# A change to a kernel

A Trainium2 kernel in Tile. Each change is traced through the code before it is run; then its result is given, and at the end why.

## The inputs

From the reference program:

~~~python
kernel_name = 'mk_adj_ffn_d2_adj_256_032f1b'
~~~

The reference program's inputs, by name, type and shape:

~~~text
x: float32 [128, 64, 256]
adj: int32 [128, 64, 64]
L0_gnn_W: float32 [256, 256]
L0_gnn_a: float32 [512, 1]
L0_ffn_router_w: float32 [8, 256]
L0_ffn_w1: float32 [8, 256, 256]
L0_ffn_b1: float32 [8, 256]
L0_ffn_w2: float32 [8, 256, 256]
L0_ffn_b2: float32 [8, 256]
L1_gnn_W: float32 [256, 256]
L1_gnn_a: float32 [512, 1]
L1_ffn_Wg: float32 [256, 8]
L1_ffn_bg: float32 [8]
L1_ffn_bias: float32 [8]
L1_ffn_W1: float32 [8, 256, 512]
L1_ffn_b1: float32 [8, 512]
L1_ffn_W2: float32 [8, 512, 256]
L1_ffn_b2: float32 [8, 256]
~~~

## The kernel

This version passes the check below.

~~~python
from contextlib import ExitStack
import concourse.bass as bass
import concourse.tile as tile
from concourse import mybir
from concourse.masks import make_identity, make_upper_triangular
from concourse._compat import with_exitstack
F32 = mybir.dt.float32
I32 = mybir.dt.int32
AF = mybir.ActivationFunctionType
ALU = mybir.AluOpType
AX = mybir.AxisListType
SP = mybir.EngineType.SP
ORDERED = {SP, mybir.EngineType.PE, mybir.EngineType.DVE, mybir.EngineType.Activation}
P = 128
NG = 64
D = 256
KD = D // P
E = 8
TT = 4
TB = TT * P
NEG_BIG = 9000000000000000.0
LN_EPS = 1e-5
ALPHA = 0.2
SL = 256
ST = SL // P
ROW = [D + 2, D + 4]
META = D
@with_exitstack
def adj_ffn_kernel(
    ctx: ExitStack,
    tc: tile.TileContext,
    x: bass.AP,
    adj: bass.AP,
    gnn_w: list,
    gnn_a: list,
    router: list,
    w1: list,
    b1: list,
    w2: list,
    b2: list,
    bg: bass.AP,
    gbias: bass.AP,
    out: bass.AP,
):
    nc = tc.nc
    N = x.shape[0]
    NT = N // P
    NB = N // TB
    CUT = NB // 2 + 1
    CAP = N + 2 * SL
    SB = 2 * TB // SL
    FIRST = 3
    LAG = 2
    SF = SB * LAG + E - 1
    KS = (2 * LAG + 2) * SB // 2
    HC = [w.shape[2] // P for w in w1]
    O2 = [KD * h * P for h in HC]
    OB2 = [o + h * D for o, h in zip(O2, HC)]
    OB1 = [o + D for o in OB2]
    WC = [o + h for o, h in zip(OB1, HC)]
    const = ctx.enter_context(tc.tile_pool(name="const", bufs=1))
    work = ctx.enter_context(tc.tile_pool(name="work", bufs=3))
    small = ctx.enter_context(tc.tile_pool(name="small", bufs=2))
    slot = ctx.enter_context(tc.tile_pool(name="slot", bufs=2))
    ps_c = ctx.enter_context(tc.tile_pool(name="ps_c", bufs=2, space=bass.MemoryType.PSUM))
    ps_s = ctx.enter_context(tc.tile_pool(name="ps_s", bufs=1, space=bass.MemoryType.PSUM))
    x_t = x.rearrange("(b t p) d -> b p t d", t=TT, p=P)
    adj_t = adj.rearrange("(b t p) j -> b p t j", t=TT, p=P)
    out_t = out.rearrange("(b t p) d -> b p t d", t=TT, p=P)
    def dram(name, shape):
        return nc.dram_tensor(name, shape, F32, kind="Internal").ap()
    lists = [dram(f"lists{l}", (E * CAP + E * SL, ROW[l])) for l in range(2)]
    bcat = [dram(f"bcat{l}", (E, P, D + HC[l])) for l in range(2)]
    mid = dram("mid", (N, D))
    res = [dram(f"res{i}", (2 * N, D)) for i in range(2)]
    mid_t = mid.rearrange("(b t p) d -> b p t d", t=TT, p=P)
    res_t = [r.rearrange("(b t p k) d -> b p t (k d)", t=TT, p=P, k=2) for r in res]
    sums_t = [mid_t, out_t]
    def part(b):
        return int(b >= CUT)
    ctx.enter_context(tc.manual_schedule(engines=ORDERED))
    ident = const.tile([P, P], F32, name="ident")
    make_identity(nc, ident)
    imod = const.tile([P, NG], F32, name="imod")
    nc.gpsimd.tensor_tensor(imod, ident[:, 0:NG], ident[:, NG : 2 * NG], ALU.add)
    same = const.tile([P, P], F32, name="same")
    nc.gpsimd.memset(same, 0.0)
    for g in range(2):
        r = slice(g * NG, (g + 1) * NG)
        nc.gpsimd.memset(same[r, r], 1.0)
    nhalf = const.tile([P, TT], F32, name="nhalf")
    nc.gpsimd.memset(nhalf, -0.5)
    before = const.tile([P, P], F32, name="before")
    make_upper_triangular(nc, before, 1.0, diag=False)
    ones = const.tile([P, P], F32, name="ones")
    nc.gpsimd.memset(ones, 1.0)
    order = const.tile([P, E], F32, name="order")
    eidx = const.tile([P, E + 1], F32, name="eidx")
    start = const.tile([P, E], F32, name="start")
    upto = const.tile([P, E, E], F32, name="upto")
    nc.gpsimd.memset(upto, 0.0)
    for e in range(E):
        nc.gpsimd.memset(order[:, e : e + 1], float(E - e))
        nc.gpsimd.memset(eidx[:, e : e + 1], float(e))
        nc.gpsimd.memset(start[:, e : e + 1], float(e * CAP))
        nc.gpsimd.memset(upto[:, e, 0 : e + 1], 1.0)
    nc.gpsimd.memset(eidx[:, E : E + 1], float(E))
    pad = const.tile([P, ST, ROW[1]], F32, name="pad")
    nc.gpsimd.memset(pad, 0.0)
    nc.gpsimd.memset(pad[:, :, META : META + 1], float(2 * N))
    nc.gpsimd.memset(pad[:, :, META + 1 : META + 2], -1.0)
    pT_bd = [const.tile([P, TT, P], F32, name=f"pT_bd{i}") for i in range(3)]
    for t in pT_bd:
        nc.gpsimd.memset(t, 0.0)
    gw, av = [], []
    def load_gw(l):
        gw.append(const.tile([P, KD, D + 2], F32, name=f"gw{l}"))
        av.append(const.tile([P, KD, 2], F32, name=f"av{l}"))
        nc.sync.dma_start(
            out=gw[l][:, :, 0:D], in_=gnn_w[l].rearrange("(k p) f -> p k f", p=P)
        )
        nc.sync.dma_start(out=av[l], in_=gnn_a[l])
    def make_gw(l):
        wt = work.tile([P, KD, D], F32, tag="xt", name=f"wt{l}", bufs=2)
        for o in range(KD):
            pt = ps_c.tile([P, D], F32, tag="a", name=f"pwt{l}_{o}")
            for k in range(KD):
                nc.tensor.transpose(
                    pt[:, k * P : (k + 1) * P], gw[l][:, k, o * P : (o + 1) * P], ident
                )
            nc.scalar.copy(wt[:, o, :], pt)
        for k in range(KD):
            pa = ps_c.tile([P, 2], F32, tag="a", name=f"pa{l}_{k}")
            for o in range(KD):
                nc.tensor.matmul(
                    pa,
                    lhsT=wt[:, o, k * P : (k + 1) * P],
                    rhs=av[l][:, o, :],
                    start=(o == 0),
                    stop=(o == KD - 1),
                )
            nc.scalar.copy(gw[l][:, k, D : D + 2], pa)
    rw = [const.tile([P, KD, E], F32, name=f"rw{l}") for l in range(2)]
    gb2 = const.tile([P, 2, E], F32, name="gb2")
    def load_router():
        for l in range(2):
            nc.sync.dma_start(out=rw[l], in_=router[l].rearrange("(k p) e -> p k e", p=P))
        nc.sync.dma_start(out=gb2[:, 0, :], in_=bg.partition_broadcast(P))
        nc.sync.dma_start(out=gb2[:, 1, :], in_=gbias.partition_broadcast(P))
    def counted(name, shape, pattern, base, mult):
        ti = work.tile(shape, I32, tag="ee", name=f"{name}_i")
        nc.gpsimd.iota(ti, pattern=pattern, base=base, channel_multiplier=mult)
        t = const.tile(shape, F32, name=name)
        nc.vector.tensor_copy(t, ti)
        return t
    def gather_biases(l):
        tb = work.tile([P, E, D + HC[l]], F32, tag="yb", name=f"tb{l}", bufs=2)
        nc.sync.dma_start(
            out=tb[:, :, 0:D],
            in_=b2[l].rearrange("e d -> (e d)").partition_broadcast(P).rearrange(
                "p (e d) -> p e d", e=E
            ),
        )
        nc.sync.dma_start(out=tb[:, :, D : D + HC[l]], in_=b1[l])
        if l == 0:
            nc.vector.tensor_scalar(tb[:, :, 0:D], tb[:, :, 0:D], -2.0, None, ALU.add)
        return tb
    def put_biases(l, tb):
        nc.sync.dma_start(out=bcat[l].rearrange("e p d -> p e d"), in_=tb)
    def ln_stats(xb, name):
        st = small.tile([P, TT, 6], F32, tag="st", name=f"st_{name}")
        mv = small.tile([P, TT, 2], F32, tag="mv", name=f"mv_{name}", bufs=4)
        for t in range(TT):
            nc.vector.bn_stats(st[:, t, :], xb[:, t, :])
            nc.vector.bn_aggr(mv[:, t, :], st[:, t, :])
        ve = small.tile([P, TT], F32, tag="ve", name=f"ve_{name}")
        nc.vector.tensor_scalar(ve, mv[:, :, 1], LN_EPS, None, ALU.add)
        rs = small.tile([P, TT], F32, tag="rs", name=f"rs_{name}", bufs=4)
        nc.gpsimd.tensor_tensor(rs, ve, nhalf, ALU.pow)
        return mv, rs
    def ln_apply(xb, stats, outs, name):
        mv, rs = stats
        nb = small.tile([P, TT], F32, tag="nb", name=f"nb_{name}", bufs=4)
        nc.vector.scalar_tensor_tensor(nb, mv[:, :, 0], -1.0, rs, ALU.mult, ALU.mult)
        for t in range(TT):
            nc.scalar.activation(
                outs(t), xb[:, t, :], AF.Identity, bias=nb[:, t : t + 1], scale=rs[:, t : t + 1]
            )
        return nb
    def transposed(src, tag, ptag, name, both):
        xt = work.tile([P, KD, TB], F32, tag=tag, name=f"xt_{name}", bufs=2)
        for k in range(KD):
            pt = ps_c.tile([P, TB], F32, tag=ptag, name=f"pt_{name}_{k}")
            for t in range(TT):
                nc.tensor.transpose(
                    pt[:, t * P : (t + 1) * P], src[:, t, k * P : (k + 1) * P], ident
                )
            if k % 2 == 0 and not both:
                nc.vector.tensor_copy(xt[:, k, :], pt)
            else:
                nc.scalar.copy(xt[:, k, :], pt)
        return xt
    def attend(l, b, blk):
        name = f"g{l}_{b}"
        xs, yb, ai = blk["in"]
        if l > 0:
            for t in range(TT):
                for k in range(2):
                    nc.vector.scalar_tensor_tensor(
                        xs[:, t, :],
                        yb[:, t, k * D : (k + 1) * D],
                        cs[:, b * TT + t, k : k + 1],
                        xs[:, t, :],
                        ALU.mult,
                        ALU.add,
                    )
        yield
        stats = ln_stats(xs, name)
        m = work.tile([P, TT, NG], F32, tag="cap", name=f"cap_{name}")
        nc.gpsimd.tensor_scalar(m, ai, 0.0, -NEG_BIG, ALU.is_le, ALU.mult)
        yield
        xn = work.tile([P, TT, D], F32, tag="xn", name=f"xn_{name}", bufs=2)
        ln_apply(xs, stats, lambda t: xn[:, t, :], name)
        yield
        xt = transposed(xn, "xt", "a", name, l == 0 and b < FIRST)
        yield
        wh = work.tile([P, TT, D + 2], F32, tag="wh", name=f"wh_{name}")
        for t in range(TT):
            pw = ps_c.tile([P, D + 2], F32, tag="a", name=f"pw_{name}_{t}")
            for k in range(KD):
                nc.tensor.matmul(
                    pw,
                    lhsT=xt[:, k, t * P : (t + 1) * P],
                    rhs=gw[l][:, k, :],
                    start=(k == 0),
                    stop=(k == KD - 1),
                )
            nc.scalar.copy(wh[:, t, :], pw)
        yield
        sm2 = work.tile([P, TT, NG], F32, tag="sm2", name=f"sm2_{name}")
        nc.vector.tensor_tensor(
            sm2,
            imod.unsqueeze(1).to_broadcast([P, TT, NG]),
            wh[:, :, D + 1 : D + 2].to_broadcast([P, TT, NG]),
            ALU.mult,
        )
        yield
        pe = ps_c.tile([P, TT, NG], F32, tag="a", name=f"pe_{name}")
        nc.tensor.matmul(pe, lhsT=same, rhs=sm2, start=True, stop=False)
        nc.tensor.matmul(
            pe,
            lhsT=ident,
            rhs=wh[:, :, D : D + 1].to_broadcast([P, TT, NG]),
            start=False,
            stop=True,
        )
        ee = work.tile([P, TT, NG], F32, tag="ee", name=f"ee_{name}")
        if l == 1:
            nc.scalar.copy(ee, pe)
            nc.vector.scalar_tensor_tensor(ee, ee, ALPHA, ee, ALU.mult, ALU.max)
            nc.vector.tensor_tensor(ee, ee, m, ALU.add)
        else:
            nc.vector.tensor_tensor(ee, pe, m, ALU.add)
        mx = small.tile([P, TT], F32, tag="emx", name=f"emx_{name}")
        nc.vector.tensor_reduce(mx, ee, AX.X, ALU.max, negate=True)
        sm = small.tile([P, TT], F32, tag="esm", name=f"esm_{name}")
        for t in range(TT):
            nc.scalar.activation(
                ee[:, t, :], ee[:, t, :], AF.Exp, bias=mx[:, t : t + 1],
                accum_out=sm[:, t : t + 1],
            )
        yield
        rc = small.tile([P, TT], F32, tag="erc", name=f"erc_{name}")
        nc.vector.reciprocal(rc, sm)
        nc.vector.tensor_tensor(ee, ee, rc.unsqueeze(2).to_broadcast([P, TT, NG]), ALU.mult)
        yield
        pp = ps_c.tile([NG, TT, P], F32, tag="a", name=f"pp_{name}")
        for t in range(TT):
            nc.tensor.transpose(pp[:, t, :], ee[:, t, :], ident)
        pT = pT_bd[(NB * l + b) % 3]
        nc.vector.tensor_copy(pT[0:NG, :, 0:NG], pp[:, :, 0:NG])
        nc.scalar.copy(pT[NG:P, :, NG:P], pp[:, :, NG:P])
        yield
        po, ex = [], []
        for h in range(TT // 2):
            po.append(ps_c.tile([P, 2, D], F32, tag="a", name=f"po_{name}_{h}"))
            for j in range(2):
                nc.tensor.matmul(
                    po[h][:, j, :],
                    lhsT=pT[:, 2 * h + j, :],
                    rhs=wh[:, 2 * h + j, 0:D],
                    start=True,
                    stop=True,
                )
            ex.append(work.tile([P, 2, D], F32, tag="ex", name=f"ex_{name}_{h}"))
            nc.scalar.activation(ex[h], po[h], AF.Exp)
        yield
        xb = work.tile([P, TT, D], F32, tag="xb", name=f"xb_{name}")
        blk["xb"] = xb
        rs = [slice(2 * h, 2 * h + 2) for h in range(TT // 2)]
        for h, r in enumerate(rs):
            nc.vector.scalar_tensor_tensor(xb[:, r, :], po[h], 0.0, xs[:, r, :], ALU.max, ALU.add)
        yield
        for h, r in enumerate(rs):
            nc.vector.scalar_tensor_tensor(
                xb[:, r, :], ex[h], 1.0, xb[:, r, :], ALU.min, ALU.add
            )
    def largest(lg, name):
        mx = small.tile([P, TT], F32, tag="mx", name=f"mx_{name}", bufs=4)
        nc.vector.tensor_reduce(mx, lg, AX.X, ALU.max)
        eq = small.tile([P, TT, E], F32, tag="eq", name=f"eq_{name}")
        nc.vector.tensor_tensor(
            eq, lg, mx.unsqueeze(2).to_broadcast([P, TT, E]), ALU.is_equal
        )
        nc.vector.tensor_tensor(
            eq, eq, order.unsqueeze(1).to_broadcast([P, TT, E]), ALU.mult
        )
        mo = small.tile([P, TT], F32, tag="mo", name=f"mo_{name}", bufs=4)
        nc.vector.tensor_reduce(mo, eq, AX.X, ALU.max)
        oh = small.tile([P, TT, E], F32, tag="oh", name=f"oh_{name}", bufs=4)
        nc.vector.tensor_tensor(
            oh, eq, mo.unsqueeze(2).to_broadcast([P, TT, E]), ALU.is_equal
        )
        return mx, mo, oh
    cs = const.tile([P, NT, 2], F32, name="cs")
    base = [start, start]
    done = [None, None]
    written = [[], []]
    filled = [[], []]
    summed = []
    def unordered(group, ins, keep=()):
        tc.declare_no_dep(
            ins.ins, group=group, keep=[i.ins for i in keep], reason="different rows"
        )
        tc.add_to_no_dep_group(group, ins.ins)
    def route(l, b, blk):
        name = f"r{l}_{b}"
        xb = blk["xb"]
        stats = ln_stats(xb, name)
        yield
        tn = work.tile([P, TT, ROW[1]], F32, tag="tn", name=f"tn_{name}")
        nb = ln_apply(xb, stats, lambda t: tn[:, t, 0:D], name)
        if l == 0:
            rs1 = small.tile([P, TT], F32, tag="rs1", name=f"rs1_{name}")
            nc.vector.tensor_scalar(rs1, stats[1], 1.0, None, ALU.add)
        yield
        tT = transposed(tn, "tT", "r", name, l == 0 and b < FIRST)
        yield
        pl = ps_c.tile([P, TT, E], F32, tag="r", name=f"pl_{name}")
        for t in range(TT):
            for k in range(KD):
                nc.tensor.matmul(
                    pl[:, t, :],
                    lhsT=tT[:, k, t * P : (t + 1) * P],
                    rhs=rw[l][:, k, :],
                    start=(k == 0),
                    stop=(k == KD - 1),
                )
        lg = small.tile([P, TT, E], F32, tag="lg", name=f"lg_{name}")
        if l == 0:
            nc.vector.tensor_copy(lg, pl)
        else:
            nc.vector.tensor_tensor(lg, pl, gb2[:, 0:1, :].to_broadcast([P, TT, E]), ALU.add)
            nc.vector.tensor_tensor(lg, lg, gb2[:, 1:2, :].to_broadcast([P, TT, E]), ALU.add)
        m1, o1, oh1 = largest(lg, f"{name}a")
        if l == 0:
            for t in range(TT):
                nc.scalar.activation(
                    xb[:, t, :], xb[:, t, :], AF.Identity, bias=nb[:, t : t + 1],
                    scale=rs1[:, t : t + 1],
                )
        ins = nc.gpsimd.dma_start(out=sums_t[l][b], in_=xb)
        if l == 1:
            unordered("sums", ins)
            summed.append(ins)
        yield
        l2 = small.tile([P, TT, E], F32, tag="l2", name=f"l2_{name}")
        nc.vector.scalar_tensor_tensor(l2, oh1, -1e30, lg, ALU.mult, ALU.add)
        m2, o2, oh2 = largest(l2, f"{name}b")
        mm = small.tile([P, TT, E], F32, tag="mm", name=f"mm_{name}")
        nc.vector.tensor_tensor(mm, oh1, oh2, ALU.add)
        q = small.tile([P, TT], F32, tag="q", name=f"q_{name}")
        nc.vector.tensor_tensor(q, m2, m1, ALU.subtract)
        yield
        nc.scalar.activation(q, q, AF.Exp)
        yield
        r = slice(b * TT, (b + 1) * TT)
        c1 = small.tile([P, TT], F32, tag="c1", name=f"c1_{name}")
        nc.vector.tensor_scalar(c1, q, 1.0, None, ALU.add)
        nc.vector.tensor_scalar(
            tn[:, :, META + 1 : META + 2], o1.unsqueeze(2), -1.0, float(E), ALU.mult, ALU.add
        )
        if l == 0:
            nc.vector.tensor_copy(tn[:, :, META : META + 1], token2[:, r].unsqueeze(2))
            w1st, w2nd, less = cs[:, r, 0:1], cs[:, r, 1:2], 0.0
        else:
            nc.vector.tensor_copy(tn[:, :, META : META + 1], token[:, r].unsqueeze(2))
            w1st, w2nd, less = tn[:, :, META + 2 : META + 3], tn[:, :, META + 3 : META + 4], 1.0
        nc.vector.reciprocal(w1st, c1.unsqueeze(2))
        nc.vector.scalar_tensor_tensor(
            w2nd, q.unsqueeze(2), less, w1st, ALU.subtract, ALU.mult
        )
        yield
        pn = ps_c.tile([P, 2, TT * E], F32, tag="r", name=f"pn_{name}")
        mf = mm.rearrange("p t e -> p (t e)")
        nc.tensor.matmul(pn[:, 0, :], lhsT=before, rhs=mf, start=True, stop=True)
        nc.tensor.matmul(pn[:, 1, :], lhsT=ones, rhs=mf, start=True, stop=True)
        at = small.tile([P, TT + 1, E], F32, tag="at", name=f"at_{name}", bufs=3)
        nc.vector.tensor_copy(at[:, 0, :], base[l])
        for t in range(TT):
            nc.vector.tensor_tensor(
                at[:, t + 1, :], at[:, t, :], pn[:, 1, t * E : (t + 1) * E], ALU.add
            )
        base[l] = at[:, TT, :]
        ps = small.tile([P, TT, E], F32, tag="ps", name=f"ps_{name}")
        nc.vector.tensor_tensor(
            ps, pn[:, 0, :].rearrange("p (t e) -> p t e", e=E), at[:, 0:TT, :], ALU.add
        )
        pos = small.tile([P, 2, TT], F32, tag="pos", name=f"pos_{name}")
        for k, oh in enumerate((oh1, oh2)):
            nc.vector.tensor_tensor(oh, oh, ps, ALU.mult)
            nc.vector.tensor_reduce(pos[:, k, :], oh, AX.X, ALU.add)
        ix = small.tile([P, 2, TT], I32, tag="ix", name=f"ix_{name}")
        nc.vector.tensor_copy(ix, pos)
        yield
        wr = []
        for t in range(TT):
            for k in range(2):
                ins = nc.gpsimd.indirect_dma_start(
                    out=lists[l],
                    out_offset=bass.IndirectOffsetOnAxis(ap=ix[:, k, t : t + 1], axis=0),
                    in_=tn[:, t, 0 : ROW[l]],
                    in_offset=None,
                )
                unordered(f"lists{l}", ins, keep=filled[l])
                wr.append(ins)
        written[l].append(wr)
        yield
        if b - (CUT if b >= CUT and l == 0 else 0) >= LAG:
            slots.take(l, b, SB, plan(l, f"p{l}_{b}", SB, False))
        if b == NB - 1 or (l == 0 and b == CUT - 1):
            fill_up(l, b)
            slots.take(l, b, SF, plan(l, f"p{l}_{b}r", SF, True), True)
    def fill_up(l, b):
        bi = small.tile([P, E], I32, tag="bi", name=f"bi{l}_{b}")
        nc.vector.tensor_copy(bi, base[l])
        wr = []
        for e in range(E):
            r = nc.values_load(
                bi[0:1, e : e + 1], engines=[SP], min_val=0, max_val=E * CAP - SL,
                skip_runtime_bounds_check_because="a list ends within its room",
            )
            ins = nc.sync.dma_start(
                out=lists[l][bass.ds(r, SL), :].rearrange("(t p) d -> p t d", p=P),
                in_=pad[:, :, 0 : ROW[l]],
            )
            unordered(f"lists{l}", ins)
            wr.append(ins)
        written[l].append(wr)
        filled[l].extend(wr)
    def plan(l, name, n, last):
        if done[l] is None:
            du = small.tile([P, E + 1], F32, tag="du", name=f"du_{name}", bufs=3)
            nc.vector.tensor_scalar(du, eidx, float(CAP // SL), None, ALU.mult)
            done[l] = du
        lf = small.tile([P, E], F32, tag="lf", name=f"lf_{name}")
        nc.vector.scalar_tensor_tensor(lf, done[l][:, 0:E], -float(SL), base[l], ALU.mult, ALU.add)
        gt = small.tile([P, E, KS], F32, tag="gt", name=f"gt_{name}")
        if not last:
            nc.vector.tensor_scalar(lf, lf, float(SL - 1), None, ALU.subtract)
        nc.vector.tensor_tensor(
            gt,
            lf.unsqueeze(2).to_broadcast([P, E, KS]),
            steps.unsqueeze(1).to_broadcast([P, E, KS]),
            ALU.is_gt,
        )
        ns = small.tile([P, E], F32, tag="ns", name=f"ns_{name}")
        nc.vector.tensor_reduce(ns, gt, AX.X, ALU.add)
        cu = small.tile([P, E, E], F32, tag="cu", name=f"cu_{name}")
        nc.vector.tensor_tensor(cu, upto, ns.unsqueeze(1).to_broadcast([P, E, E]), ALU.mult)
        cum = small.tile([P, E], F32, tag="cum", name=f"cum_{name}")
        nc.vector.tensor_reduce(cum, cu, AX.X, ALU.add)
        ge = small.tile([P, SF, E + 1], F32, tag="ge", name=f"ge_{name}")
        nc.vector.tensor_tensor(
            ge[:, 0:n, 0:E],
            cum.unsqueeze(1).to_broadcast([P, n, E]),
            snum[:, 0:n].unsqueeze(2).to_broadcast([P, n, E]),
            ALU.is_le,
        )
        es = small.tile([P, SF], F32, tag="es", name=f"es_{name}", bufs=5)
        nc.vector.tensor_reduce(es[:, 0:n], ge[:, 0:n, 0:E], AX.X, ALU.add)
        pv = small.tile([P, E + 1], F32, tag="pv", name=f"pv_{name}")
        nc.vector.tensor_tensor(pv[:, 0:E], cum, ns, ALU.subtract)
        nc.vector.tensor_scalar(pv[:, E : E + 1], eidx[:, 0:1], float(SB * LAG), None, ALU.add)
        w = small.tile([P, E + 1], F32, tag="w", name=f"w_{name}")
        nc.vector.tensor_tensor(w, done[l], pv, ALU.subtract)
        nc.vector.tensor_tensor(
            ge[:, 0:n, :],
            eidx.unsqueeze(1).to_broadcast([P, n, E + 1]),
            es[:, 0:n].unsqueeze(2).to_broadcast([P, n, E + 1]),
            ALU.is_equal,
        )
        nc.vector.tensor_tensor(
            ge[:, 0:n, :], ge[:, 0:n, :], w.unsqueeze(1).to_broadcast([P, n, E + 1]), ALU.mult
        )
        us = small.tile([P, SF], F32, tag="us", name=f"us_{name}")
        nc.vector.tensor_reduce(us[:, 0:n], ge[:, 0:n, :], AX.X, ALU.add)
        tab = small.tile([P, 2, SF], I32, tag="tab", name=f"tab_{name}", bufs=5)
        nc.vector.tensor_tensor(tab[:, 0, 0:n], us[:, 0:n], snum[:, 0:n], ALU.add)
        nc.vector.tensor_scalar(tab[:, 1, 0:n], es[:, 0:n], float(E - 1), None, ALU.min)
        if last:
            tk = ns
        else:
            tk = small.tile([P, E], F32, tag="tk", name=f"tk_{name}")
            nc.vector.tensor_scalar(tk, pv[:, 0:E], -1.0, float(n), ALU.mult, ALU.add)
            nc.vector.scalar_tensor_tensor(tk, tk, 0.0, ns, ALU.max, ALU.min)
        du = small.tile([P, E + 1], F32, tag="du", name=f"du2_{name}", bufs=3)
        nc.vector.tensor_copy(du[:, E : E + 1], done[l][:, E : E + 1])
        nc.vector.tensor_tensor(du[:, 0:E], done[l][:, 0:E], tk, ALU.add)
        done[l] = du
        if last:
            at = small.tile([P, E], F32, tag="bu", name=f"bu_{name}")
            nc.vector.tensor_scalar(at, du[:, 0:E], float(SL), None, ALU.mult)
            base[l] = at
        return es, tab, sum(written[l], [])
    def fetch(l, name, s, tab, filled):
        u = nc.values_load(
            tab[0:1, 0, s : s + 1], engines=[SP], min_val=0, max_val=(E * CAP + E * SL) // SL - 1,
            skip_runtime_bounds_check_because="the plan's units are within the lists",
        )
        xg = slot.tile([P, ST, ROW[1]], F32, tag="xg", name=f"xg_{name}", bufs=8)
        ins = nc.sync.dma_start(
            out=xg[:, :, 0 : ROW[l]],
            in_=lists[l][bass.ds(u * SL, SL), :].rearrange("(t p) d -> p t d", p=P),
        )
        unordered(f"lists{l}", ins, keep=filled)
        return xg
    class Slots:
        def __init__(self):
            self.all = []
            self.nf = self.nw = self.nx = self.nh = self.ny = 0
            self.limit = 0
            self.ready = None
            self.last = []
        def take(self, l, b, n, plan, rest=False):
            es, tab, ins = plan
            for s in range(n):
                self.all.append(
                    {"l": l, "s": s, "es": es, "tab": tab, "filled": ins,
                     "part": part(b), "sums": list(summed), "rest": rest}
                )
        def fetch(self):
            self.limit = self.nf
            while self.nf < min(len(self.all), self.ny + 8):
                sl = self.all[self.nf]
                sl["xg"] = fetch(sl["l"], f"s{self.nf}", sl["s"], sl["tab"], sl["filled"])
                self.nf += 1
        def weights(self):
            k = self.nw
            self.nw += 1
            sl = self.all[k]
            l = sl["l"]
            e = nc.values_load(
                sl["tab"][0:1, 1, sl["s"] : sl["s"] + 1], engines=[SP], min_val=0, max_val=E - 1,
                skip_runtime_bounds_check_because="the plan's experts are below E",
            )
            wc = slot.tile([P, WC[l]], F32, tag="wc", name=f"wc_s{k}", bufs=4)
            nc.sync.dma_start(
                out=wc[:, 0 : O2[l]].rearrange("p (k f) -> p k f", k=KD),
                in_=w1[l][bass.ds(e, 1), :, :].rearrange("o (k p) f -> p (o k) f", p=P),
            )
            nc.sync.dma_start(
                out=wc[:, O2[l] : OB2[l]].rearrange("p (k f) -> p k f", k=HC[l]),
                in_=w2[l][bass.ds(e, 1), :, :].rearrange("o (k p) f -> p (o k) f", p=P),
            )
            nc.sync.dma_start(
                out=wc[:, OB2[l] : WC[l]],
                in_=bcat[l][bass.ds(e, 1), :, :].rearrange("o p f -> (o p) f"),
            )
            sl["wc"] = wc
        def ahead(self):
            while self.nw < min(self.ny + 4, len(self.all)):
                self.weights()
        def x(self):
            k = self.nx
            if k == min(self.limit, self.nf) or k > self.nh:
                return
            self.nx += 1
            sl = self.all[k]
            self.ahead()
            xg = sl["xg"]
            px = ps_s.tile([P, KD, SL], F32, tag="px", name=f"px_s{k}")
            for c in range(KD):
                for t in range(ST):
                    nc.tensor.transpose(
                        px[:, c, t * P : (t + 1) * P], xg[:, t, c * P : (c + 1) * P], ident
                    )
            xT = slot.tile([P, KD, SL], F32, tag="xT", name=f"xT_s{k}")
            nc.vector.tensor_copy(xT, px)
            to = slot.tile([P, ST], I32, tag="to", name=f"to_s{k}", bufs=8)
            other = xg[:, :, META + 1], sl["es"][:, sl["s"] : sl["s"] + 1]
            if sl["l"] == 0:
                nc.vector.scalar_tensor_tensor(
                    to, *other, xg[:, :, META], ALU.not_equal, ALU.add
                )
            else:
                if sl["rest"]:
                    free = slot.tile([P, ST], F32, tag="free", name=f"free_s{k}")
                    nc.vector.tensor_tensor(free, xg[:, :, META], place, ALU.subtract)
                    le = slot.tile([P, ST, SL], F32, tag="le", name=f"le_s{k}", bufs=1)
                    for t in range(ST):
                        nc.vector.tensor_scalar(
                            le[:, t, :], places, free[:, t : t + 1], None, ALU.is_ge
                        )
                    sl["le"] = le
                else:
                    nc.vector.tensor_copy(to, xg[:, :, META])
                cf = slot.tile([P, ST], F32, tag="cf", name=f"cf_s{k}", bufs=6)
                nc.vector.scalar_tensor_tensor(
                    cf, *other, xg[:, :, META + 3], ALU.not_equal, ALU.mult
                )
                nc.vector.tensor_tensor(cf, cf, xg[:, :, META + 2], ALU.add)
                sl["cf"] = cf
            sl["xT"], sl["to"] = xT, to
        def spare(self, k):
            sl = self.all[k]
            at = sl["xg"][:, :, META]
            le = sl["le"]
            pu = ps_c.tile([P, ST], F32, tag="r", name=f"pu_s{k}")
            for u in range(ST):
                for t in range(ST):
                    nc.tensor.matmul(
                        pu[:, u : u + 1],
                        lhsT=le[:, t, u * P : (u + 1) * P],
                        rhs=ones[:, 0:1],
                        start=(t == 0),
                        stop=(t == ST - 1),
                    )
            ix = slot.tile([P, ST], F32, tag="ix", name=f"ix_s{k}")
            nc.vector.scalar_tensor_tensor(ix, place, -2.0 * N, pu, ALU.add, ALU.add)
            nc.vector.scalar_tensor_tensor(ix, at, 2.0 * N, ix, ALU.is_equal, ALU.mult)
            nc.vector.tensor_tensor(sl["to"], ix, at, ALU.add)
        def h(self):
            k = self.nh
            self.weighted()
            if k == self.nx or k == self.ny + 2:
                return
            self.nh += 1
            sl = self.all[k]
            l = sl["l"]
            wc, xT = sl["wc"], sl["xT"]
            hT = slot.tile([P, HC[l], SL], F32, tag="hT", name=f"hT_s{k}")
            for f in range(0, HC[l], 2):
                ph = ps_s.tile([P, 2, SL], F32, tag="ph", name=f"ph_s{k}_{f}", bufs=2)
                for j in range(2):
                    for c in range(KD):
                        o = c * HC[l] * P + (f + j) * P
                        nc.tensor.matmul(
                            ph[:, j, :],
                            lhsT=wc[:, o : o + P],
                            rhs=xT[:, c, :],
                            start=(c == 0),
                            stop=(c == KD - 1),
                        )
                for j in range(2):
                    nc.scalar.activation(
                        hT[:, f + j, :], ph[:, j, :], AF.Gelu if l == 0 else AF.Relu,
                        bias=wc[:, OB1[l] + f + j : OB1[l] + f + j + 1],
                    )
            sl["hT"] = hT
            if l == 1 and sl["rest"]:
                self.spare(k)
        def y(self):
            k = self.ny
            self.weighted()
            if k == self.nh:
                return
            self.ny += 1
            sl = self.all[k]
            l = sl["l"]
            wc, hT = sl["wc"], sl["hT"]
            py = ps_s.tile([P, ST, D], F32, tag="py", name=f"py_s{k}")
            for t in range(ST):
                for f in range(HC[l]):
                    nc.tensor.matmul(
                        py[:, t, :],
                        lhsT=hT[:, f, t * P : (t + 1) * P],
                        rhs=wc[:, O2[l] + f * D : O2[l] + (f + 1) * D],
                        start=(f == 0),
                        stop=(f == HC[l] - 1),
                    )
            ys = slot.tile([P, ST, D], F32, tag="ys", name=f"ys_s{k}", bufs=4)
            nc.vector.tensor_tensor(
                ys, py, wc[:, OB2[l] : OB1[l]].unsqueeze(1).to_broadcast([P, ST, D]), ALU.add
            )
            sl["ys"] = ys
            for t in range(ST):
                if l == 0:
                    ins = nc.gpsimd.indirect_dma_start(
                        out=res[sl["part"]],
                        out_offset=self.row(sl, t),
                        in_=ys[:, t, :],
                        in_offset=None,
                        bounds_check=2 * N - 1,
                        oob_is_err=False,
                    )
                    unordered(f"res{sl['part']}", ins)
            if l == 1:
                self.ready = k
            self.ahead()
        def row(self, sl, t):
            return bass.IndirectOffsetOnAxis(ap=sl["to"][:, t : t + 1], axis=0)
        def weighted(self):
            k = self.ready
            if k is None:
                return
            self.ready = None
            sl = self.all[k]
            ys, cf = sl["ys"], sl["cf"]
            now = []
            for t in range(ST):
                nc.scalar.activation(
                    ys[:, t, :], ys[:, t, :], AF.Identity, scale=cf[:, t : t + 1]
                )
                ins = nc.gpsimd.indirect_dma_start(
                    out=out,
                    out_offset=self.row(sl, t),
                    in_=ys[:, t, :],
                    in_offset=None,
                    compute_op=ALU.add,
                )
                unordered("sums", ins, keep=self.last + sl["sums"])
                now.append(ins)
            self.last = now
    def load_block(l, b, first=None):
        tag, bufs = ("yb", 2) if l == 0 and b == FIRST else ("xs", 3)
        xs = work.tile([P, TT, D], F32, tag=tag, name=f"xs{l}_{b}", bufs=bufs)
        yb = None
        nc.sync.dma_start(out=xs, in_=(mid_t if l else x_t)[b])
        if first:
            first()
        if l:
            yb = work.tile([P, TT, 2 * D], F32, tag="yb", name=f"yb{l}_{b}", bufs=2)
            nc.sync.dma_start(out=yb, in_=res_t[part(b)][b])
        ai = work.tile([P, TT, NG], I32, tag="adj", name=f"adj{l}_{b}")
        nc.sync.dma_start(out=ai, in_=adj_t[b])
        return xs, yb, ai
    def rest_of_lists(l):
        for e in range(E):
            r = E * CAP + e * SL
            nc.sync.dma_start(
                out=lists[l][r : r + SL, :].rearrange("(t p) d -> p t d", p=P),
                in_=pad[:, :, 0 : ROW[l]],
            )
    slots = Slots()
    blks = [{"l": l, "b": b} for l in range(2) for b in range(NB)]
    def there(i):
        return 0 <= i < len(blks) and blks[i]
    def load(i, first=None):
        if there(i):
            k = blks[i]
            if k["l"]:
                assert all(s["l"] or s["part"] != part(k["b"]) for s in slots.all[slots.ny :])
            k["in"] = load_block(k["l"], k["b"], first)
            k["a"] = attend(k["l"], k["b"], k)
    def a(i, n=1):
        if there(i):
            for _ in range(n):
                next(blks[i]["a"], None)
    def r(i, n=1):
        if there(i):
            k = blks[i]
            if "r" not in k:
                k["r"] = route(k["l"], k["b"], k)
            for _ in range(n):
                next(k["r"], None)
    h, y, x = slots.h, slots.y, slots.x
    load(0, lambda: load_gw(0))
    load(1)
    load(2)
    load_router()
    load(FIRST)
    a(0, 2)
    make_gw(0)
    a(0)
    a(1, 2)
    token2 = counted("token2", [P, NT], [[2 * P, NT]], 0, 2)
    token = counted("token", [P, NT], [[P, NT]], 0, 1)
    place = counted("place", [P, ST], [[P, ST]], 0, 1)
    att = lambda b: [(a, b)] * 9 + [(a, b, 2), (a, b)]
    chains = [
        (0, att(0)[3:] + [(r, 0)] * 10),
        (1, att(1)[2:] + [(r, 1)] * 10),
        (2, att(2) + [(r, 2)] * 9),
        (8, att(3) + [(r, 3)] * 2),
        (12, [(a, 4)] * 3),
    ]
    turn = 0
    while any(c for _, c in chains):
        for first, chain in chains:
            if turn >= first and chain:
                stage, *what = chain.pop(0)
                stage(*what)
        if turn == 2:
            places = counted("places", [P, SL], [[1, SL]], 0, 0)
            steps = counted("steps", [P, KS], [[SL, KS]], 0, 0)
            snum = counted("snum", [P, SF], [[1, SF]], 0, 0)
            tb = gather_biases(0)
        if turn == 5:
            put_biases(0, tb)
            load_gw(1)
            tb = gather_biases(1)
            put_biases(1, tb)
        if turn in (6, 8):
            load(4 + (turn - 6) // 2)
        if turn == 11:
            make_gw(1)
            for l in range(2):
                rest_of_lists(l)
        turn += 1
    r(2)
    slots.fetch()
    slots.ahead()
    for t in range(FIRST, len(blks)):
        n = t + 1
        more = slots.nf - slots.ny > SB or len(slots.all) - slots.ny > SB
        if t + 3 != NB:
            load(t + 3)
        a(n)
        h()
        x()
        a(n)
        r(t - 1)
        a(n)
        h()
        r(t)
        slots.fetch()
        if more:
            x()
        a(n)
        r(t)
        if t + 2 != NB:
            a(t + 2)
        y()
        a(n)
        (h if more else x)()
        r(t)
        a(n)
        y()
        a(t + 2, 1 + (t + 2 == NB))
        if more:
            x()
        a(n)
        r(t)
        h()
        a(n)
        if more:
            y()
        x()
        a(n)
        h()
        r(n)
        y()
        a(t + 2)
        r(t)
        r(t)
        y()
        slots.fetch()
        x()
        r(n)
        r(t)
        if t + 3 == NB:
            load(t + 3)
    r(len(blks) - 1)
    slots.fetch()
    h()
    x()
    while slots.ny < len(slots.all):
        h()
        x()
        y()
        slots.fetch()
    slots.weighted()
def kernel(**inputs):
    import numpy as _np
    import concourse.bacc as _bacc
    from concourse.bass_utils import run_bass_kernel_spmd as _run
    a = {n: _np.ascontiguousarray(v) for n, v in inputs.items()}
    def laid(v):
        return _np.ascontiguousarray(v)
    def scores(v):
        return laid(v.reshape(2, KD, P).transpose(2, 1, 0))
    def hidden(v):
        return laid(v.reshape(E, -1, P).transpose(2, 0, 1))
    nc = _bacc.Bacc("TRN2", target_bir_lowering=False, num_devices=1)
    arrays = {}
    def given(name, v):
        arrays[f"in_{name}_dram"] = v
        return nc.dram_tensor(
            f"in_{name}_dram", v.shape, mybir.dt.from_np(v.dtype), kind="ExternalInput"
        ).ap()
    n, g, d = a["x"].shape
    args = [
        given("x", a["x"].reshape(n * g, d)),
        given("adj", a["adj"].reshape(n * g, g)),
        [given(f"gnn_w{l}", a[f"L{l}_gnn_W"]) for l in range(2)],
        [given(f"gnn_a{l}", scores(a[f"L{l}_gnn_a"])) for l in range(2)],
        [given("router0", laid(a["L0_ffn_router_w"].T)), given("router1", a["L1_ffn_Wg"])],
        [given("w1_0", a["L0_ffn_w1"]), given("w1_1", a["L1_ffn_W1"])],
        [given("b1_0", hidden(a["L0_ffn_b1"])), given("b1_1", hidden(a["L1_ffn_b1"]))],
        [given("w2_0", a["L0_ffn_w2"]), given("w2_1", a["L1_ffn_W2"])],
        [given("b2_0", a["L0_ffn_b2"]), given("b2_1", a["L1_ffn_b2"])],
        given("bg", a["L1_ffn_bg"]),
        given("bias", a["L1_ffn_bias"]),
    ]
    out = nc.dram_tensor("out_dram", (n * g, d), F32, kind="ExternalOutput").ap()
    with tile.TileContext(nc) as tc:
        adj_ffn_kernel(tc, *args, out)
    r = _run(nc, [arrays], core_ids=[0])
    return r.results[0]["out_dram"].reshape(n, g, d)
~~~

## The check

Each version is built for the chip and then run in the instruction-level simulator with its race detector on. The run must end, and the outputs must be finite and agree with the reference within bounds. A version can fail by a data race, a semaphore race, a deadlock, NaN or inf, wrong values, a read of memory that it has not written, or a refusal by the build. The simulator fills memory that was never written with NaN and refuses most reads of bytes that still belong to an earlier tile. Tile gives a tile its slot at its first write; tiles of one tag take their slots in the order in which the code first writes them, while other ready work may be reordered; a deadlock over slots is found when the kernel is built.

## Change 1, to the kernel above

~~~diff
--- before.py
+++ after.py
@@ -75,7 +75,6 @@
     res = [dram(f"res{i}", (2 * N, D)) for i in range(2)]
     mid_t = mid.rearrange("(b t p) d -> b p t d", t=TT, p=P)
     res_t = [r.rearrange("(b t p k) d -> b p t (k d)", t=TT, p=P, k=2) for r in res]
-    sums_t = [mid_t, out_t]
     def part(b):
         return int(b >= CUT)
     ctx.enter_context(tc.manual_schedule(engines=ORDERED))
@@ -88,6 +87,8 @@
     for g in range(2):
         r = slice(g * NG, (g + 1) * NG)
         nc.gpsimd.memset(same[r, r], 1.0)
+    mean = const.tile([P, P], F32, name="mean")
+    nc.gpsimd.memset(mean, 1.0 / D)
     nhalf = const.tile([P, TT], F32, name="nhalf")
     nc.gpsimd.memset(nhalf, -0.5)
     before = const.tile([P, P], F32, name="before")
@@ -120,6 +121,12 @@
             out=gw[l][:, :, 0:D], in_=gnn_w[l].rearrange("(k p) f -> p k f", p=P)
         )
         nc.sync.dma_start(out=av[l], in_=gnn_a[l])
+    def centred(w, n, name):
+        pm = ps_c.tile([P, n], F32, tag="a", name=f"pm_{name}")
+        for k in range(KD):
+            nc.tensor.matmul(pm, lhsT=mean, rhs=w[:, k, :], start=(k == 0), stop=(k == KD - 1))
+        for k in range(KD):
+            nc.vector.tensor_tensor(w[:, k, :], w[:, k, :], pm, ALU.subtract)
     def make_gw(l):
         wt = work.tile([P, KD, D], F32, tag="xt", name=f"wt{l}", bufs=2)
         for o in range(KD):
@@ -140,6 +147,7 @@
                     stop=(o == KD - 1),
                 )
             nc.scalar.copy(gw[l][:, k, D : D + 2], pa)
+        centred(gw[l], D + 2, f"gw{l}")
     rw = [const.tile([P, KD, E], F32, name=f"rw{l}") for l in range(2)]
     gb2 = const.tile([P, 2, E], F32, name="gb2")
     def load_router():
@@ -169,18 +177,18 @@
         nc.sync.dma_start(out=bcat[l].rearrange("e p d -> p e d"), in_=tb)
     def ln_stats(xb, name):
         st = small.tile([P, TT, 6], F32, tag="st", name=f"st_{name}")
-        mv = small.tile([P, TT, 2], F32, tag="mv", name=f"mv_{name}", bufs=4)
+        mv = small.tile([P, TT, 2], F32, tag="mv", name=f"mv_{name}", bufs=6)
         for t in range(TT):
             nc.vector.bn_stats(st[:, t, :], xb[:, t, :])
             nc.vector.bn_aggr(mv[:, t, :], st[:, t, :])
         ve = small.tile([P, TT], F32, tag="ve", name=f"ve_{name}")
         nc.vector.tensor_scalar(ve, mv[:, :, 1], LN_EPS, None, ALU.add)
-        rs = small.tile([P, TT], F32, tag="rs", name=f"rs_{name}", bufs=4)
+        rs = small.tile([P, TT], F32, tag="rs", name=f"rs_{name}", bufs=6)
         nc.gpsimd.tensor_tensor(rs, ve, nhalf, ALU.pow)
         return mv, rs
     def ln_apply(xb, stats, outs, name):
         mv, rs = stats
-        nb = small.tile([P, TT], F32, tag="nb", name=f"nb_{name}", bufs=4)
+        nb = small.tile([P, TT], F32, tag="nb", name=f"nb_{name}", bufs=6)
         nc.vector.scalar_tensor_tensor(nb, mv[:, :, 0], -1.0, rs, ALU.mult, ALU.mult)
         for t in range(TT):
             nc.scalar.activation(
@@ -219,10 +227,7 @@
         m = work.tile([P, TT, NG], F32, tag="cap", name=f"cap_{name}")
         nc.gpsimd.tensor_scalar(m, ai, 0.0, -NEG_BIG, ALU.is_le, ALU.mult)
         yield
-        xn = work.tile([P, TT, D], F32, tag="xn", name=f"xn_{name}", bufs=2)
-        ln_apply(xs, stats, lambda t: xn[:, t, :], name)
-        yield
-        xt = transposed(xn, "xt", "a", name, l == 0 and b < FIRST)
+        xt = transposed(xs, "xt", "a", name, l == 0 and b < FIRST)
         yield
         wh = work.tile([P, TT, D + 2], F32, tag="wh", name=f"wh_{name}")
         for t in range(TT):
@@ -235,7 +240,7 @@
                     start=(k == 0),
                     stop=(k == KD - 1),
                 )
-            nc.scalar.copy(wh[:, t, :], pw)
+            nc.scalar.activation(wh[:, t, :], pw, AF.Identity, scale=stats[1][:, t : t + 1])
         yield
         sm2 = work.tile([P, TT, NG], F32, tag="sm2", name=f"sm2_{name}")
         nc.vector.tensor_tensor(
@@ -306,7 +311,7 @@
                 xb[:, r, :], ex[h], 1.0, xb[:, r, :], ALU.min, ALU.add
             )
     def largest(lg, name):
-        mx = small.tile([P, TT], F32, tag="mx", name=f"mx_{name}", bufs=4)
+        mx = small.tile([P, TT], F32, tag="mx", name=f"mx_{name}", bufs=6)
         nc.vector.tensor_reduce(mx, lg, AX.X, ALU.max)
         eq = small.tile([P, TT, E], F32, tag="eq", name=f"eq_{name}")
         nc.vector.tensor_tensor(
@@ -315,9 +320,9 @@
         nc.vector.tensor_tensor(
             eq, eq, order.unsqueeze(1).to_broadcast([P, TT, E]), ALU.mult
         )
-        mo = small.tile([P, TT], F32, tag="mo", name=f"mo_{name}", bufs=4)
+        mo = small.tile([P, TT], F32, tag="mo", name=f"mo_{name}", bufs=6)
         nc.vector.tensor_reduce(mo, eq, AX.X, ALU.max)
-        oh = small.tile([P, TT, E], F32, tag="oh", name=f"oh_{name}", bufs=4)
+        oh = small.tile([P, TT, E], F32, tag="oh", name=f"oh_{name}", bufs=6)
         nc.vector.tensor_tensor(
             oh, eq, mo.unsqueeze(2).to_broadcast([P, TT, E]), ALU.is_equal
         )
@@ -338,13 +343,7 @@
         xb = blk["xb"]
         stats = ln_stats(xb, name)
         yield
-        tn = work.tile([P, TT, ROW[1]], F32, tag="tn", name=f"tn_{name}")
-        nb = ln_apply(xb, stats, lambda t: tn[:, t, 0:D], name)
-        if l == 0:
-            rs1 = small.tile([P, TT], F32, tag="rs1", name=f"rs1_{name}")
-            nc.vector.tensor_scalar(rs1, stats[1], 1.0, None, ALU.add)
-        yield
-        tT = transposed(tn, "tT", "r", name, l == 0 and b < FIRST)
+        tT = transposed(xb, "tT", "r", name, l == 0 and b < FIRST)
         yield
         pl = ps_c.tile([P, TT, E], F32, tag="r", name=f"pl_{name}")
         for t in range(TT):
@@ -357,20 +356,19 @@
                     stop=(k == KD - 1),
                 )
         lg = small.tile([P, TT, E], F32, tag="lg", name=f"lg_{name}")
-        if l == 0:
-            nc.vector.tensor_copy(lg, pl)
-        else:
-            nc.vector.tensor_tensor(lg, pl, gb2[:, 0:1, :].to_broadcast([P, TT, E]), ALU.add)
-            nc.vector.tensor_tensor(lg, lg, gb2[:, 1:2, :].to_broadcast([P, TT, E]), ALU.add)
+        nc.vector.tensor_tensor(
+            lg, pl, stats[1].unsqueeze(2).to_broadcast([P, TT, E]), ALU.mult
+        )
+        for i in range(2 * l):
+            nc.vector.tensor_tensor(
+                lg, lg, gb2[:, i : i + 1, :].to_broadcast([P, TT, E]), ALU.add
+            )
         m1, o1, oh1 = largest(lg, f"{name}a")
-        if l == 0:
-            for t in range(TT):
-                nc.scalar.activation(
-                    xb[:, t, :], xb[:, t, :], AF.Identity, bias=nb[:, t : t + 1],
-                    scale=rs1[:, t : t + 1],
-                )
-        ins = nc.gpsimd.dma_start(out=sums_t[l][b], in_=xb)
+        yield
+        tn = work.tile([P, TT, ROW[1]], F32, tag="tn", name=f"tn_{name}")
+        nb = ln_apply(xb, stats, lambda t: tn[:, t, 0:D], name)
         if l == 1:
+            ins = nc.gpsimd.dma_start(out=out_t[b], in_=xb)
             unordered("sums", ins)
             summed.append(ins)
         yield
@@ -383,6 +381,16 @@
         nc.vector.tensor_tensor(q, m2, m1, ALU.subtract)
         yield
         nc.scalar.activation(q, q, AF.Exp)
+        yield
+        if l == 0:
+            rs1 = small.tile([P, TT], F32, tag="rs1", name=f"rs1_{name}")
+            nc.vector.tensor_scalar(rs1, stats[1], 1.0, None, ALU.add)
+            for t in range(TT):
+                nc.scalar.activation(
+                    xb[:, t, :], xb[:, t, :], AF.Identity, bias=nb[:, t : t + 1],
+                    scale=rs1[:, t : t + 1],
+                )
+            nc.gpsimd.dma_start(out=mid_t[b], in_=xb)
         yield
         r = slice(b * TT, (b + 1) * TT)
         c1 = small.tile([P, TT], F32, tag="c1", name=f"c1_{name}")
@@ -780,20 +788,21 @@
     load(2)
     load_router()
     load(FIRST)
-    a(0, 2)
+    a(0, 3)
     make_gw(0)
-    a(0)
-    a(1, 2)
+    centred(rw[0], E, "rw0")
+    a(1, 3)
     token2 = counted("token2", [P, NT], [[2 * P, NT]], 0, 2)
     token = counted("token", [P, NT], [[P, NT]], 0, 1)
     place = counted("place", [P, ST], [[P, ST]], 0, 1)
-    att = lambda b: [(a, b)] * 9 + [(a, b, 2), (a, b)]
+    att = lambda b: [(a, b, 2)] + [(a, b)] * 6 + [(a, b, 2), (a, b)]
+    rou = lambda b: [(r, b, 2), (r, b, 2)] + [(r, b)] * 6
     chains = [
-        (0, att(0)[3:] + [(r, 0)] * 10),
-        (1, att(1)[2:] + [(r, 1)] * 10),
-        (2, att(2) + [(r, 2)] * 9),
-        (8, att(3) + [(r, 3)] * 2),
-        (12, [(a, 4)] * 3),
+        (0, att(0)[2:] + rou(0)),
+        (2, att(1)[2:] + rou(1)),
+        (2, att(2) + rou(2)),
+        (8, att(3) + [(r, 3)]),
+        (12, [(a, 4, 2)]),
     ]
     turn = 0
     while any(c for _, c in chains):
@@ -815,6 +824,7 @@
             load(4 + (turn - 6) // 2)
         if turn == 11:
             make_gw(1)
+            centred(rw[1], E, "rw1")
             for l in range(2):
                 rest_of_lists(l)
         turn += 1
@@ -839,6 +849,7 @@
             x()
         a(n)
         r(t)
+        r(t)
         if t + 2 != NB:
             a(t + 2)
         y()
@@ -860,14 +871,13 @@
         a(n)
         h()
         r(n)
+        r(t)
         y()
-        a(t + 2)
         r(t)
         r(t)
         y()
         slots.fetch()
         x()
-        r(n)
         r(t)
         if t + 3 == NB:
             load(t + 3)
~~~

### Trace

1. The diff, hunk by hunk.
   - `sums_t` goes. A const `mean` [P,P] of 1/D arrives.
   - `centred` takes one ps_c tag "a" tile and subtracts it from a weight tile in place. It runs on gw0, gw1, rw0 and rw1.
   - mv, rs, nb, mx, mo and oh get 6 slots instead of 4.
   - `attend` loses `xn`. The transposes read `xs`, and `wh` is scaled by rs.
   - `route` transposes `xb` and scales the logits by rs. `tn` is written after them, and the layer-0 `mid` store moves past the Exp.
   - The chains and the main loop get new stage counts.

2. Algebra. The matmul with `mean` gives, in every partition, sum over k,p of w/256, which is the column mean. Since LN(x)·W = rs·(x−mu)·W = rs·x·(W−colmean), scaling `pw` by `stats[1][:, t:t+1]` is the same value, with tokens in partitions. Columns D and D+1 hold W·a. Are they centred consistently? `centred(gw[l], D + 2, ...)` runs after `nc.scalar.copy(gw[l][:, k, D : D + 2], pa)`, so they are, and `wt` was taken from the uncentred W before it. `for i in range(2 * l)` adds both biases at l=1 and none at l=0, after the scale. The +1 that `xb` carries from the ELU form cancels in centred columns up to fp32 rounding.

3. Operands of `centred`. pm is at most 258·4 = 1032 bytes, within one 2 KiB bank. The subtraction has one PSUM input and writes SBUF. Could the k=0 subtraction overwrite w before the k=1 matmul reads its part? It reads `pm`, which the k=1 matmul also writes, so it follows both matmuls. `lg` reads only `pl` from PSUM, with rs in SBUF. The Trainium skill (PSUM page) allows VectorE one PSUM tensor input, so both are legal. The scalar activation from PSUM with a [P,1] scale is legal too.

4. Attend stages are now: 1 residual, 2 stats, 3 xt, 4 wh, 5 sm2, 6 ee, 7 rc, 8 pT, 9 po, 10 xb, 11 the last. `att` covers 2+6+2+1 = 11. `a(0, 3)` and `att(0)[2:]` meet at stage 4, and block 1 likewise. Block 4 gets 2 stages in the chains, then nine a(n) at t=3: 11. A middle block gets 2 as t+2 and 9 as n. At t+2 == NB the first call is skipped and the second runs 2. The counts agree.

5. Route stages are 11: stats, tT, logits, tn, second choice, Exp, mid, weights, positions, scatter, take. `rou` covers 10; blocks 0 and 1 do nothing in the take stage. Block 2 gets 10 and then `r(2)`. Block 3 has 1. Iteration t gives r(t) 1+2+1+1+1+2+1 = 9 times, so 10, and the next `r(t-1)` is the 11th. The final block gets `r(len(blks) - 1)`. Take stays at its old place, so the assertion in `load` sees the same `slots.all` and `slots.ny`. `r(n)` comes after the ninth a(n), when `xb` is complete.

6. Is tag "xt" (2 slots) a deadlock at the start? xt of block 0 stays live across `make_gw(0)`, wt0 takes the other slot, then `a(1, 3)` wants a third before block 0 reaches stage 4. A strict ring would wait for block 0's later PE reads. Slots come from a free pool, though, and wt0 ends with the pa matmuls already ahead in PE order. The starting kernel also needs this: block 3's xs and tb0 fill tag "yb", and tb1 is loaded while that xs is live. With a ring the SP queue would stop before `load(4)`, which block 4's early DVE stages need ahead of block 3's last xs reads. So xt of block 1 takes wt0's slot. Turn 0 frees block 0's, turn 2 frees block 1's, block 2 writes at turn 3, block 3 holds one over turns 9 and 10, and wt1 comes after turn 11's stages. No cycle.

7. Turns for routes. Block 0: s1-2 at 7, s3-4 at 8, s5..s10 at 9..14. Block 1: 9, 10, 11..16. Block 2: 11, 12, 13..18.
   - mm (2 slots, s5 to s9): block 0 over 9-13, block 1 over 11-15, block 2 from 13. At turn 13 block 0's chain entry is issued first, so its s9 matmuls precede block 2's write on every queue. It closes.
   - q (2, s5 to s8): 9-12, 11-14, 13-16. Fits.
   - oh (6): 2+2+1 live at turn 12, and two are freed before block 2's second at 13.
   - xb (3): 5-11, 7-13, 9-15, and block 3 at 15. Fits; in the main loop t and n make two.
   - tn (3): 8-14, 10-16, 12-18; block 3 writes it in the loop.
   - rs (6): at most about four live. nb: three. tT holds one at a time.

8. PSUM tag "a" across stages. po is live from 9 to 10, in one chain entry. In the loop these are the seventh and eighth a(n), with the Exp-only `r(t)` and h between; h uses "ph" or "r". Nothing takes "a" while both po slots are held.

9. Start-up queue order. `centred(rw[0], ...)` needs the router load. SP issues it before `load(FIRST)`, whose adj tile waits for m of block 0; that m depends only on earlier loads. rw1 is centred at turn 11, long before layer 1. block 0's xt needs only xs0 and ident.

10. The moved store. ACT reads `xb` for `tn` at s4 and rewrites it at s7; PE reads it at s2. These are ordinary tile accesses, so dependencies are generated. The `mid_t[b]` store is not in a no-dep group, and the layer-1 load of that block comes many iterations later. tn gets 0:D at s4 and META columns at s8, before the s10 scatter, so every scattered byte is written. `summed` is appended at s4, before that block's take at s11, so the kept edges still cover it.

11. SBUF: xn frees 2·4 KiB; mean adds 512 bytes and the small tags add a few hundred. Space shrinks overall.

12. Weighing. The riskiest access is block 1's xt write in `a(1, 3)`, closed by wt0's freed slot; next is mm at turn 13, closed by chain order. A small residual is a near-tied router choice flipped by different rounding. The forecast is that the version passes.

Verdict before the run: it passes the check (chance of passing: 89 in 100).

### Result

The version passed the check. It also gave the right result on a Trainium2 chip.

## Why change 1 passed

A near version deadlocked:

~~~text
DeadlockException: Deadlock detected!
Tile oh_r0_2a_789 (needed by I-790, InstTensorTensor from kernel.py::326) is waiting for a slot of tag 'oh' of pool 'small' (bufs=4); all of that tag's slots are held by oh_r0_0a_517, oh_r0_0b_564, oh_r0_1a_642, oh_r0_1b_686.
If the tiles on a line above must be live at the same time, raise bufs= for their tag or give some of them another tag.
  line 927, in kernel: with tile.TileContext(nc) as tc:
~~~

From that version to this one:

~~~diff
--- before.py
+++ after.py
@@ -312,5 +312,5 @@
             )
     def largest(lg, name):
-        mx = small.tile([P, TT], F32, tag="mx", name=f"mx_{name}", bufs=4)
+        mx = small.tile([P, TT], F32, tag="mx", name=f"mx_{name}", bufs=6)
         nc.vector.tensor_reduce(mx, lg, AX.X, ALU.max)
         eq = small.tile([P, TT, E], F32, tag="eq", name=f"eq_{name}")
@@ -321,7 +321,7 @@
             eq, eq, order.unsqueeze(1).to_broadcast([P, TT, E]), ALU.mult
         )
-        mo = small.tile([P, TT], F32, tag="mo", name=f"mo_{name}", bufs=4)
+        mo = small.tile([P, TT], F32, tag="mo", name=f"mo_{name}", bufs=6)
         nc.vector.tensor_reduce(mo, eq, AX.X, ALU.max)
-        oh = small.tile([P, TT, E], F32, tag="oh", name=f"oh_{name}", bufs=4)
+        oh = small.tile([P, TT, E], F32, tag="oh", name=f"oh_{name}", bufs=6)
         nc.vector.tensor_tensor(
             oh, eq, mo.unsqueeze(2).to_broadcast([P, TT, E]), ALU.is_equal
~~~

The place that decides between the two versions is tag `oh` in the start-up chains. `largest` writes one `oh` at route stage 3 and one at stage 5. Both stay live until stage 9, where `nc.vector.tensor_tensor(oh, oh, ps, ALU.mult)` and the reduce use them.

By the new chains, block 0 writes them at turns 8 and 9 and releases them at turn 13. Block 1 writes at turns 10 and 11, and block 2's first comes at turn 12. Five are then live. At turn 13 block 0's entry runs first and frees two before block 2's second, so the peak stays five and `bufs=6` covers it.

The near version had `bufs=4`. Its message names the same state: `oh_r0_2a_789` waits while `oh_r0_0a_517`, `oh_r0_0b_564`, `oh_r0_1a_642` and `oh_r0_1b_686` hold every slot. The code puts block 0's releasing vector operations after that write, and `manual_schedule` lists DVE in `ORDERED`, so the wait closes on itself. The message gives the slot rule; the code gives the order.

By count, `mx` and `mo` peak below five, so their larger `bufs` are not what this deadlock needed (not run separately).

The values hold because `centred` subtracts each weight column's mean, and scaling by `stats[1]` afterwards gives the LayerNorm product.

The trace in hindsight. Step 7 decided it: "2+2+1 live at turn 12, and two are freed before block 2's second at 13" is exactly the state in the near version's message, and six slots cover it.

Step 7 is false in "nb: three": `nb` lives over turns 8-11, 10-13 and 12-15 for blocks 0 to 2, so the start-up peak is two.

Step 12 weighs block 1's xt write and mm and leaves out `oh`, where the near version deadlocked with four slots. That does not make it false for this version: `oh` peaks at five of six slots, while mm fills both of its two slots and depends on issue order at turn 13.

Step 6 rested on slots coming from a free pool rather than a strict ring; the pass settles that the xt order builds. The rounding doubt in step 12 is settled for the test's inputs by the check and the chip run.

To carry over. When a change lengthens a staged pipeline or alters its chain offsets, list for each shared tag the turn of first write and of last read per block, and compare the peak, in issue order within the turn, with `bufs`.
